# A change to a kernel

A Trainium2 kernel in raw Bass. Each change is traced through the code before it is run; then its result is given, and at the end why.

## The inputs

From the reference program:

~~~python
kernel_name = 'mk_perceiver_d1_seqx_r2_d00bf1'
~~~

The reference program's inputs, by name, type and shape:

~~~text
x: float32 [1, 512, 512]
ctx_1024: float32 [1, 8192, 512]
L0_xattn_Wq: float32 [512, 512]
L0_xattn_bq: float32 [512]
L0_xattn_Wk: float32 [512, 512]
L0_xattn_bk: float32 [512]
L0_xattn_Wv: float32 [512, 512]
L0_xattn_bv: float32 [512]
L0_xattn_Wo: float32 [512, 512]
L0_xattn_bo: float32 [512]
L0_attn_W_Q: float32 [512, 512]
L0_attn_W_K: float32 [512, 512]
L0_attn_W_V: float32 [512, 512]
L0_attn_W_O: float32 [512, 512]
L0_attn_q_ln_w: float32 [32]
L0_attn_q_ln_b: float32 [32]
L0_attn_k_ln_w: float32 [32]
L0_attn_k_ln_b: float32 [32]
L0_attn_sparse_W_V: float32 [16, 32, 128]
L0_attn_sparse_W_O: float32 [16, 128, 32]
L0_ffn_Wg: float32 [512, 8]
L0_ffn_W1: float32 [8, 512, 1024]
L0_ffn_b1: float32 [8, 1024]
L0_ffn_W2: float32 [8, 1024, 512]
L0_ffn_b2: float32 [8, 512]
~~~

## The kernel

This version passes the check below. Parts that the changes do not touch are left out, as marked.

~~~python
from contextlib import ExitStack
import concourse.bass as bass
from concourse import mybir
F32 = mybir.dt.float32
F32R = mybir.dt.float32r
BF16 = mybir.dt.bfloat16
U32 = mybir.dt.uint32
ALU = mybir.AluOpType
ACT = mybir.ActivationFunctionType
AX = mybir.AxisListType
P = 128
D = 512
DC = D // P
N = 512
NT = N // P
# ... lines 16 to 18 left out
KT = CH // P
H = 16
HD = D // H
HG = P // HD
G = H // HG
SCALE = HD ** -0.5
EPS = 1e-5
KEEP = 128
TOPM = 128
E = 8
# ... lines 29 to 31 left out
STK = 3 * HD
SPILL = 7
# ... lines 34 to 36 left out
BLOCKS = NCH // 2
PER_BLOCK = G * NT * 2
ITEMS = ([("k", 0), ("k", 1)]
# ... lines 40 to 42 left out
MROW = STK
class Ctx:
    pass
def f32(ap):
    return ap.bitcast(F32)
def allocators(nc, stack, tag):
    def sb(name, shape, dt=F32):
        return stack.enter_context(nc.sbuf_tensor(f"{tag}_{name}", shape, dt))
    def pb(name, shape, dt=F32):
        return stack.enter_context(nc.psum_tensor(f"{tag}_{name}", shape, dt))
    def sem(name):
        return stack.enter_context(nc.semaphore(f"{tag}_{name}"))
# ... lines 55 to 60 left out
        mm = pe.matmul(out, left, right, start=(n == 0), stop=(n == 3 * len(a) - 1))
# ... lines 62 to 64 left out
    raw = c.raw[i % 2]
# ... lines 66 to 72 left out
    two = slice(2 * w, 2 * w + 2)
# ... lines 74 to 81 left out
        sb, pb, _ = allocators(nc, stack, "prep")
        def sem(name):
            c.spent.append(nc.alloc_semaphore(name=f"prep_{name}"))
            return c.spent[-1]
# ... lines 86 to 88 left out
        std = sb("std", [P, NT])
        rstd = sb("rstd", [P, NT])
        h = sb("h", [P, NT, D])
        hT = sb("hT", [P, DC, N])
        tp = [pb(f"tp{i}", [P, N]) for i in range(2)]
# ... lines 94 to 96 left out
        s_stats, s_var, s_std, s_rstd, s_h = sem("stats"), sem("var"), sem("std"), sem("rstd"), sem("h")
        s_tp, s_hT, s_q, s_qT, s_qhi, s_qlo, s_whi, s_wlo = (
            sem(n) for n in ("tp", "hT", "q", "qT", "qhi", "qlo", "whi", "wlo"))
        block = stack.enter_context(nc.Block())
        @block.sync
        def _(sp):
            def weights(name):
                return c.dram[name].rearrange("(k p) o -> p k o", p=P)
            sp.dma_start(c.x[:, :, :], c.dram["x"].rearrange("(t p) d -> p t d", p=P)).then_inc(x_in, 16)
            sp.dma_start(w_raw["wq"][:, :, :], weights("WqT")).then_inc(wq_in, 16)
            sp.dma_start(c.raw[0][:, :, :], c.dram["ctx"][0]).then_inc(c.ctx_in[0], 16)
            sp.dma_start(w_raw["wk"][:, :, :], weights("WkT")).then_inc(wk_in, 16)
            sp.dma_start(c.raw[1][:, :, :], c.dram["ctx"][1]).then_inc(c.ctx_in[1], 16)
            sp.dma_start(w_raw["wv"][:, :, :], weights("WvT")).then_inc(wv_in, 16)
            for w in range(2):
                store_keys(sp, c, 0, w, 2 * w + 2)
            sp.wait_ge(small_in, 48)
        @block.gpsimd
        def _(pool):
            pool.memset(c.ident[:, :], 0.0).then_inc(s_ident, 1)
            pool.wait_ge(s_ident, 1)
            pool.affine_select(out=c.ident[:, :], in_=c.ident[:, :], compare_op=ALU.not_equal, fill=1.0,
                               base=0, pattern=[[-1, P]], channel_multiplier=1).then_inc(s_ident, 1)
            pool.memset(c.ones[:, :], 1.0).then_inc(s_const, 1)
            pool.wait_ge(s_const, 1)
            split_chunk(pool, c, 0)
            split_chunk(pool, c, 1)
            pool.wait_ge(s_whi, 2)
            pool.tensor_tensor(c.wv_lo[:, :, :], w_raw["wv"][:, :, :], f32(c.wv_hi[:, :, :]), ALU.subtract).then_inc(s_const, 1)
# ... lines 126 to 147 left out
        def _(dve):
            dve.wait_ge(x_in, 16)
            layer_norm(dve, c.x, h, stats, mv, std, rstd, s_stats, s_var, s_std, s_rstd, s_h)
            dve.wait_ge(s_whi, 1)
            dve.tensor_tensor(c.wk_lo[:, :, :], w_raw["wk"][:, :, :], f32(c.wk_hi[:, :, :]), ALU.subtract).then_inc(s_wlo, 1)
            for g in range(G):
                dve.wait_ge(s_qT, g + 1)
                dve.tensor_copy(c.q_hi[:, g, :], h[:, g, :]).then_inc(s_qhi, 1)
                dve.wait_ge(s_qhi, g + 1)
                dve.tensor_tensor(c.q_lo[:, g, :], h[:, g, :], f32(c.q_hi[:, g, :]), ALU.subtract).then_inc(s_qlo, 1)
            for g in range(G):
                dve.wait_ge(c.k_hi_done, g + 1)
                dve.scalar_tensor_tensor(out=c.k_lo[:, g, :], in0=c.proj[g % 2][:, :], scalar=c.bk[:, g:g + 1],
                                         in1=f32(c.k_hi[0][:, g, :]), op0=ALU.add, op1=ALU.subtract).then_inc(c.k_lo_done, 1)
# ... lines 162 to 202 left out
def project_context(nc, c):
# ... lines 204 to 215 left out
        at, end = begun(i), min(begun(i + 1), WHOLE * (len(ITEMS) * KT - FIRST))
# ... lines 217 to 222 left out
    with ExitStack() as stack:
        sb, pb, _ = allocators(nc, stack, "ctx")
        used = []
        def sem(name):
            used.append(nc.alloc_semaphore(name=f"ctx_{name}"))
            return used[-1]
        hi, lo, k_hi, k_lo, proj = c.hi, c.lo, c.k_hi, c.k_lo, c.proj
# ... lines 230 to 233 left out
        best = sb("best", [P, H * NT, BLOCKS])
        dif = pb("dif", [P, 2 * CH])
        tot = [pb(f"tot{i}", [P, 2 * CH]) for i in range(2)]
        s_out, k_hi_done, k_lo_done = c.s_out, c.k_hi_done, c.k_lo_done
        v_done, s_pair, s_dif, s_size, s_tot, s_max, s_best, s_stack = (
            sem(n) for n in ("v_done", "pair", "dif", "size", "tot", "max", "best", "stack"))
# ... lines 240 to 243 left out
        block = stack.enter_context(nc.Block())
# ... lines 245 to 248 left out
        def _(sp):
# ... lines 250 to 259 left out
            for o in range(4 * len(ITEMS)):
# ... lines 261 to 266 left out
                w, two = at // 2, slice(at - 1, at + 1)
# ... lines 268 to 282 left out
        def _(pool):
            def pairs(m):
                pool.wait_ge(k_hi_done, 8 * (m + 1))
                if m >= 2:
                    pool.wait_ge(s_tot, PER_BLOCK * (m - 1))
                even, odd = f32(k_hi[0][:, :, :]), f32(k_hi[1][:, :, :])
                pool.tensor_tensor(k_sum[m % 2][:, :, :], even, odd, ALU.add).then_inc(s_pair, 1)
                pool.tensor_tensor(k_dif[m % 2][:, :, :], even, odd, ALU.subtract).then_inc(s_pair, 1)
            for i in range(2, len(ITEMS)):
                if i % 4 == 2 and i > 2:
                    pairs(i // 4)
                split_chunk(pool, c, i)
        @block.tensor
        def _(pe):
            def project(o, begin, end):
                kind, n = ITEMS[o // 4]
# ... lines 299 to 307 left out
                cols = slice(at * P, at * P + P)
# ... lines 309 to 317 left out
            def scores(i, out, keys, done):
                m, g, t, half = place(i)
                for r in range(2):
                    rows = slice(HD * (2 * half + r), HD * (2 * half + r) + HD)
# ... lines 322 to 345 left out
        def _(act):
            def evacuate(o):
                kind, n = ITEMS[o // 4]
                at, bank = o % 4, proj[o % 2][:, :]
# ... lines 350 to 372 left out
        def _(dve):
            def low(o):
                kind, n = ITEMS[o // 4]
# ... lines 376 to 402 left out
def stack_copies(engine, stacks, part, place, s_copy):
    for j in range(HG):
        src, dst = part[HD * j:HD * j + HD, :, :], stacks[HD * place:HD * place + HD, j::HG, :]
        if engine.engine == mybir.EngineType.SP:
            engine.dma_start(f32(dst), src).then_inc(s_copy, 16)
        elif engine.engine == mybir.EngineType.Activation:
            engine.activation(dst, src, ACT.Copy).then_inc(s_copy, 1)
        else:
            engine.tensor_copy(dst, src).then_inc(s_copy, 1)
def attend_context(nc, c):
    CHUNKS = 3
    PER_G = NCH * KT
    TILES = G * PER_G
    SLOTS = 6
    PAIRS = 3
# ... lines 418 to 426 left out
    with ExitStack() as stack:
        sb, pb, sem = allocators(nc, stack, "att")
        kst = [sb(f"kst{b}", [STK + 2, HG, CH], F32R) for b in range(CHUNKS)]
        val = [sb(f"val{b}", [P, KT, P]) for b in range(CHUNKS)]
        pr = sb("pr", [P, SLOTS, HG, N])
        tot = [sb(f"tot{b}", [P, HG, N]) for b in range(2)]
        rs = sb("rs", [P, N])
        whole = sb("whole", [P, N])
        sc = [pb(f"sc{s}", [P, 2 * N]) for s in range(PAIRS)]
        o, den = pb("o", [P, N]), pb("den", [P, N])
        k_in = [sem(f"k_in{b}") for b in range(CHUNKS)]
        v_in = [sem(f"v_in{b}") for b in range(CHUNKS)]
        s_ones, s_sc, s_exp, s_pv, s_add, s_sum, s_whole = (
            sem(n) for n in ("ones", "sc", "exp", "pv", "add", "sum", "whole"))
        s_rs, s_norm, s_out = sem("rs"), sem("norm"), sem("out")
        s_row = [sem(f"row{half}") for half in range(2)]
        shift_hi = sb("shift_hi", [P, H, NT], F32R)
        stats = sb("stats", [P, NT, 6])
        mv = sb("mv", [P, NT, 2])
        std = sb("std", [P, NT])
        rstd = sb("rstd", [P, NT])
# ... lines 448 to 454 stand in the diff
        s_shift, s_turned = sem("shift"), sem("turned")
        shift = c.yT[:, 0, :].rearrange("p (t w) -> p t w", w=P)
        stage, s_stage = c.yT[:, 1, :], sem("stage")
        parts = shift.rearrange("p t (j w) -> p j t w", w=HD)
        def turn(pe, out):
            for t in range(NT):
                mm = pe.transpose(out[:, t * P:(t + 1) * P], shift[:, t, :], c.ident[:, :])
            mm.then_inc(s_turned, 1)
        def take_row(engine, h, bank, done):
            j = h % HG
            src, dst = bank[HD * j:HD * j + 2, 0:N], c.stacks[MROW:MROW + 2, h, :]
            if engine.engine == mybir.EngineType.Activation:
                engine.activation(dst, src, ACT.Copy).then_inc(done, 1)
            else:
                engine.tensor_copy(dst, src).then_inc(done, 1)
        def weigh(engine, g):
# ... lines 471 to 492 stand in the diff
                pool.memset(f32(kst[b][MROW:MROW + 2, :, :]), 1.0).then_inc(s_ones, 1)
            pool.wait_ge(s_ones, CHUNKS)
            pool.wait_ge(bo_in, 16)
            for t in range(NT):
                pool.tensor_tensor(c.x[:, t, :], c.x[:, t, :], c.yT[:, 2, :], ALU.add).then_inc(s_bo, 1)
            pool.wait_ge(s_bo, NT)
            for g in range(G - 1):
                if g:
                    pool.wait_ge(s_out, g)
                pool.wait_ge(s_stage, g + 1)
                for h in range(HG * (g + 1), HG * (g + 2)):
                    take_row(pool, h, stage, s_row[0])
                    pool.wait_ge(s_row[0], HG // 2 + h - HG + 1)
# ... lines 506 to 513 stand in the diff
                g, chunk, b = m // NCH, m % NCH, m % CHUNKS
                if m >= CHUNKS:
                    sp.wait_ge(s_sc, 2 * KT * (m - CHUNKS + 1))
                for row, part in ((0, 0), (1, 1), (2, 0)):
                    sp.dma_start(f32(kst[b][HD * row:HD * row + HD, :, :]),
                                 c.k_dram[chunk, g, part].rearrange("(j d) k -> d j k", j=HG)).then_inc(k_in[b], 16)
                if m >= CHUNKS:
                    sp.wait_ge(s_pv, KT * (m - CHUNKS + 1))
                sp.dma_start(val[b][:, :, :], c.v_dram[chunk, g]).then_inc(v_in[b], 16)
                if m == NCH // 2:
                    sp.dma_start(c.yT[:, 2, :], c.dram["bo"].broadcast_to([P, D])).then_inc(bo_in, 16)
                    load_affine(sp, c)
                if NCH <= m < NCH + 2 * len(SELF_WEIGHTS) and m % 2:
                    load_self_weight(sp, c, m // 2 - NCH // 2)
                if m == 2 * NCH:
# ... lines 529 to 535 stand in the diff
            pe.wait_ge(s_shift, 4)
            turn(pe, sc[0])
            pe.wait_ge(s_ones, CHUNKS)
            for half in range(2):
                pe.wait_ge(s_row[half], HG // 2)
            def scores(pair):
                T, s = divmod(pair, 2)
# ... lines 543 to 545 left out
                if T % PER_G == 0 and s == 0 and T:
                    pe.wait_ge(s_row[0], HG // 2 + HG * (T // PER_G))
                if pair >= PAIRS:
                    pe.wait_ge(s_exp, pair - PAIRS + 1)
                for r in range(2):
                    j = 2 * s + r
                    mm = pe.matmul(sc[pair % PAIRS][:, r * N:(r + 1) * N], kst[m % CHUNKS][:, j, at:at + P],
# ... lines 553 to 566 left out
            def sums(b):
                last = (starts + [TILES])[b + 1] - 1
# ... lines 569 to 613 left out
        def _(act):
# ... lines 615 to 617 left out
            for T in range(TILES):
# ... lines 619 to 621 left out
                for s in range(2):
                    act.wait_ge(s_sc, 2 * T + s + 1)
                    act.activation(pr[:, T % SLOTS, 2 * s:2 * s + 2, :],
                                   sc[(2 * T + s) % PAIRS][:, :].rearrange("p (j q) -> p j q", j=2), ACT.Exp,
                                   scale=SCALE).then_inc(s_exp, 1)
# ... lines 627 to 638 left out
        def _(dve):
            def shifts(g):
                heads = slice(HG * g, HG * g + HG)
# ... lines 642 to 652 left out
            def add(T):
# ... lines 654 to 715 left out
def add_and_normalise(nc, c, name, srcT, w, w_in, hT, h):
    with ExitStack() as stack:
        sb, pb, sem = allocators(nc, stack, name)
        stats = sb("stats", [P, NT, 6])
        mv = sb("mv", [P, NT, 2])
        std = sb("std", [P, NT])
        rstd = sb("rstd", [P, NT])
        acc = [pb(f"acc{t}", [P, D]) for t in range(NT)]
        tp = pb("tp", [P, DC, N])
        s_mm, s_x, s_stats, s_var, s_std, s_h, s_tp, s_hT = (
            sem(n) for n in ("mm", "x", "stats", "var", "std", "h", "tp", "hT"))
        block = stack.enter_context(nc.Block())
        @block.tensor
        def _(pe):
            pe.wait_ge(w_in, 16)
            for t in range(NT):
                for k in range(DC):
                    mm = pe.matmul(acc[t][:, :], srcT[:, k, t * P:(t + 1) * P], w[:, k, :],
                                   start=(k == 0), stop=(k == DC - 1))
                mm.then_inc(s_mm, 1)
            for t in range(NT):
                pe.wait_ge(s_h, t + 1)
                for k in range(DC):
                    mm = pe.transpose(tp[:, k, t * P:(t + 1) * P], h[:, t, k * P:(k + 1) * P], c.ident[:, :])
            mm.then_inc(s_tp, 1)
# ... lines 741 to 762 left out
        def _(act):
            for t in range(NT):
                act.wait_ge(s_var, t + 1)
                act.activation(std[:, t:t + 1], std[:, t:t + 1], ACT.Sqrt).then_inc(s_std, 1)
            act.wait_ge(s_tp, 1)
            for k in range(DC // 2, DC):
                act.activation(hT[:, k, :], tp[:, k, :], ACT.Copy).then_inc(s_hT, 1)
            act.wait_ge(s_hT, DC // 2)
# ... lines 771 to 774 left out
def add_up(pool, out, src, room, s_add, done):
    half = src.shape[-1] // 2
    pool.tensor_tensor(room[:, :, 0:half], src[:, :, 0:half], src[:, :, half:], ALU.add).then_inc(s_add, 1)
    while half > 1:
        half, done = half // 2, done + 1
        pool.wait_ge(s_add, done)
        dst = room[:, :, 0:half] if half > 1 else out.unsqueeze(2)
        pool.tensor_tensor(dst, room[:, :, 0:half], room[:, :, half:2 * half], ALU.add).then_inc(s_add, 1)
    return done + 1
def load_mixing(sp, c, s_mm):
    wv, wo = mixing_parts(c)
    for j in range(HG):
        sp.dma_start(wv[HD * j:HD * j + HD, :, :], c.dram["spVT"]).then_inc(c.mix_in, 16)
    sp.wait_ge(s_mm, NT)
    for i in range(2):
        part = c.dram["spOT"][:, HD // 2 * i:HD // 2 * i + HD // 2, :]
        for j in range(2 * HG):
            sp.dma_start(wo[i][H * j:H * j + H, :, :], part).then_inc(c.mix_in, 16)
SELF_WEIGHTS = ("sWqT", "sWkT", "sWvT", "sWoT")
def load_self_weight(sp, c, n):
    w, s_in = ((c.swqT, c.sq_in), (c.swkT, c.sk_in), (c.swvT, c.sv_in), (c.swoT, c.so_in))[n]
    sp.dma_start(w[:, :, :], c.dram[SELF_WEIGHTS[n]].rearrange("(k p) o -> p k o", p=P)).then_inc(s_in, 16)
def load_affine(sp, c):
    for j in range(HG):
        sp.dma_start(c.aff[HD * j:HD * j + HD, :], c.dram["affine"]).then_inc(c.aff_in, 16)
def self_projections(nc, c):
# ... lines 801 to 842 stand in the diff
                for k in range(DC):
                    mm = pe.matmul(out[:, :], c.hT[:, k, t * P:(t + 1) * P], w[:, k, :],
                                   start=(k == 0), stop=(k == DC - 1))
                return mm
# ... lines 847 to 859 stand in the diff
                    pe.wait_ge(c.sk_in, 16)
# ... lines 861 to 936 stand in the diff
        s_v, s_val, s_om, s_bv, s_bo = (sem(n) for n in ("v", "val", "om", "bv", "bo"))
        rs = sb("rs", [P, N])
        held = sb("held", [P, 2, N])
        s_take = sem("take")
        full = [pb(f"full{i}", [P, N]) for i in range(2)]
        rows = pb("rows", [P, N])
# ... lines 943 to 983 stand in the diff
                    at = slice(HD * j, HD * j + HD)
                    pe.matmul(o[at, :], c.sval[:, u, P * g + HD * j:P * g + HD * j + HD], pr[:, T % 2, j, :],
                              start=(u == 0), stop=(u == NT - 1))
                for j in range(HG):
# ... lines 988 to 1000 stand in the diff
                if i % NT == NT - 1 and (i + LEAD) // NT <= H:
                    turn((i + LEAD) // NT - 1)
                if i % STEPS == 0:
                    pe.wait_ge(s_row, HG * (i // STEPS + 1))
                scores(i)
                if i % HG == HG - 1 and i >= 2 * HG - 1:
                    weighted(i // HG - 1)
            weighted(G * NT - 1)
        @block.scalar
# ... lines 1010 to 1023 stand in the diff
                    act.wait_ge(s_pv, T - 1)
                act.wait_ge(s_sc, i + 1)
                act.activation(pr[:, T % 2, i % HG, :], sc[i % 3][:, :], ACT.Exp, scale=SCALE).then_inc(s_exp, 1)
                if i % NT == NT - 1 and (i + LEAD) // NT <= H:
                    to_rows((i + LEAD) // NT - 1)
        @block.gpsimd
        def _(pool):
# ... lines 1031 to 1033 left out
            done = add_up(pool, om[:, 0:HD // 2], wo[0], room, s_om, 0)
            pool.wait_ge(s_om, done)
            done = add_up(pool, om[:, HD // 2:], wo[1], room, s_om, done)
            pool.wait_ge(s_om, done)
            done = add_up(pool, vm[:, :], wv, room, s_om, done)
            pool.wait_ge(s_om, done)
            pool.tensor_scalar(om[:, :], om[:, :], 1.0 / TOPM, None, ALU.mult).then_inc(s_om, 1)
            pool.wait_ge(s_om, done + 1)
            pool.wait_ge(s_bv, 1)
            for j in range(HG):
                rows_ = slice(HD * j, HD * j + HD)
                pool.tensor_scalar(c.mix_bv[rows_, H * j:H * j + H], vm[rows_, :], 1.0 / TOPM, None, ALU.mult).then_inc(s_bv, 1)
                pool.wait_ge(s_bv, 2 + j)
            bo = c.mix_bo
            for half in range(2):
                rows_ = slice(64 * half, 64 * half + 64)
                pool.tensor_copy(bo[rows_, :, :], om[rows_, :].unsqueeze(1).broadcast_to([64, HG, HD])).then_inc(s_bo, 1)
                pool.wait_ge(s_bo, 3 * half + 1)
                pool.affine_select(out=bo[rows_, :, :], in_=bo[rows_, :, :], compare_op=ALU.is_ge, fill=0.0, base=0,
                                   pattern=[[-H, HG], [0, HD]], channel_multiplier=1).then_inc(s_bo, 1)
                pool.wait_ge(s_bo, 3 * half + 2)
                pool.affine_select(out=bo[rows_, :, :], in_=bo[rows_, :, :], compare_op=ALU.is_ge, fill=0.0, base=H - 1,
                                   pattern=[[H, HG], [0, HD]], channel_multiplier=-1).then_inc(s_bo, 1)
# ... lines 1057 to 1104 stand in the diff
        blank = sb("blank", [P, D])
        flat = sb("flat", [P, G, N])
        z = sb("z", [P, 2, N])
        left = sb("left", [P, 2, N])
        top = sb("top", [P, 2, 8])
# ... lines 1110 to 1112 left out
        s_zp, s_z, s_zs, s_y, s_yT = (sem(n) for n in ("zp", "z", "zs", "y", "yT"))
        s_top, s_left, s_flat_act, s_flat_dve = sem("top"), sem("left"), sem("flat_act"), sem("flat_dve")
        s_blank, s_wiped = sem("blank"), sem("wiped")
        block = stack.enter_context(nc.Block())
        def regroup(j, i):
            rows_per_block = N // H
            dst = flat[HD * i:HD * i + HD, :, :].rearrange("d b (t g j) -> d b t g j", g=G, j=HG)[:, :, :, :, j]
            src = c.aoT[HD * j:HD * j + HD, :, :].rearrange("d g (b i t) -> d b i t g", i=HG, t=rows_per_block)[:, :, i, :, :]
# ... lines 1121 to 1137 left out
        def _(pool):
            pool.memset(blank[:, :], 0.0).then_inc(s_blank, 1)
# ... lines 1140 to 1165 left out
        def _(pe):
            pe.wait_ge(s_flat_act, HG * HG // 2)
            pe.wait_ge(s_flat_dve, HG * HG // 2)
            for g in range(G):
                mm = pe.matmul(zp[g // 2][64 * (g % 2):64 * (g % 2) + 64, :], c.mix_bv[:, :], flat[:, g, :], start=True, stop=True)
                if g % 2:
                    mm.then_inc(s_zp, 1)
            for g in range(G):
                pe.wait_ge(s_zs, g // 2 + 1)
                rows = slice(64 * (g % 2), 64 * (g % 2) + 64)
                pe.matmul(yp[g][:, :], c.mix_bo[rows, :, :].rearrange("p j d -> p (j d)"), zs[rows, g // 2, :],
                          start=True, stop=True).then_inc(s_y, 1)
        @block.scalar
        def _(act):
            for j in range(HG // 2):
                for i in range(HG):
                    dst, src = regroup(j, i)
                    act.activation(dst, src, ACT.Copy).then_inc(s_flat_act, 1)
        @block.scalar
        def _(act):
            for g in range(G):
                act.wait_ge(s_y, g + 1)
                act.activation(c.yT[:, g, :], yp[g][:, :], ACT.Copy).then_inc(s_yT, 1)
            act.wait_ge(s_yT, G)
def route(nc, c):
    with ExitStack() as stack:
        sb, pb, sem = allocators(nc, stack, "rt")
        iota = sb("iota", [P, E])
        turn = sb("turn", [P, SPILL])
        earlier = sb("earlier", [P, P])
# ... lines 1196 to 1207 left out
        two = sb("two", [P, NT])
# ... lines 1209 to 1213 left out
        place = sb("place", [P, NT, E])
# ... lines 1215 to 1220 left out
        tp = pb("tp", [P, N])
        s_lg, s_step, s_exp, s_set, s_mask, s_rank, s_score, s_tp, s_scT = (
            sem(n) for n in ("lg", "step", "exp", "set", "mask", "rank", "score", "tp", "scT"))
        s_sub, s_slot, s_owner = sem("sub"), sem("slot"), sem("owner")
        block = stack.enter_context(nc.Block())
        @block.gpsimd
        def _(pool):
            pool.iota(iota[:, :], pattern=[[1, E]], base=0, channel_multiplier=0,
                      allow_small_or_imprecise_dtypes=True).then_inc(s_set, 1)
            pool.iota(turn[:, :], pattern=[[1, SPILL]], base=0, channel_multiplier=0,
                      allow_small_or_imprecise_dtypes=True).then_inc(s_set, 1)
            pool.memset(every[:, :], 1.0).then_inc(s_set, 1)
            pool.iota(c.number[:, :], pattern=[[1, P]], base=0, channel_multiplier=0,
                      allow_small_or_imprecise_dtypes=True).then_inc(s_set, 1)
            pool.wait_ge(s_set, 4)
            pool.affine_select(out=earlier[:, :], in_=every[:, :], compare_op=ALU.is_gt, fill=0.0,
                               base=0, pattern=[[1, P]], channel_multiplier=-1).then_inc(s_set, 1)
# ... lines 1238 to 1257 left out
        def _(act):
            act.wait_ge(s_sub, 1)
            act.activation(ex[:, :, :], ex[:, :, :], ACT.Exp).then_inc(s_exp, 1)
            act.wait_ge(s_tp, 1)
            act.activation(c.scT[:, :], tp[0:E, :], ACT.Copy).then_inc(s_scT, 1)
            act.wait_ge(s_scT, 1)
        @block.vector
        def _(dve):
# ... lines 1266 to 1271 left out
            def wide(ap, n=E):
                return ap.unsqueeze(2).broadcast_to([P, NT, n])
# ... lines 1274 to 1328 left out
    TILES = E + SPILL
    KEPT = TILES - 2
    with ExitStack() as stack:
        sb, pb, sem = allocators(nc, stack, "ex")
        w1, w2 = c.w1, c.w2
        room = f32(c.stacks[:, :, :])
# ... lines 1335 to 1347 left out
        bias = [yp[0][:, :], yp[1][:, :], *halves]
        last = [*halves, tx[:, :, :].rearrange("p k q -> p (k q)"), spare[:, :]]
        s_own, s_bias, s_plus, s_step, s_part, s_turn, s_back, s_last, s_full = (
            sem(n) for n in ("own", "bias", "plus", "step", "part", "turn", "back", "last", "full"))
# ... lines 1352 to 1356 left out
        block = stack.enter_context(nc.Block())
        @block.sync
        def _(sp):
            def rows(tau):
                if tau >= XIN:
                    sp.wait_ge(s_tx, tau - XIN + 1)
                sp.dma_start(xin[tau % XIN], c.rows_dram[tau * P:tau * P + P, :]).then_inc(x_in[tau % XIN], 16)
# ... lines 1364 to 1560 left out
def perceiver_layer(nc, dram):
# ... lines 1562 to 1567 left out
    with ExitStack() as whole:
        sb, pb, sem = allocators(nc, whole, "g")
        c.ident = sb("ident", [P, P])
        c.ones = sb("ones", [P, HD])
        c.x = sb("x", [P, NT, D])
        c.hT = sb("hT", [P, DC, N])
        c.bq, c.bk, c.bv = sb("bq", [P, DC]), sb("bk", [P, DC]), sb("bv", [P, DC])
        c.neg = sb("neg", [P, H, NT])
        c.stacks = sb("stacks", [P, H, N], F32R)
# ... lines 1577 to 1592 left out
                sem(n) for n in ("hi", "lo", "out", "k_hi_done", "k_lo_done"))
            prepare(nc, c)
            project_context(nc, c)
        with ExitStack() as own:
            sb, pb, sem = allocators(nc, own, "o")
            c.swoT = sb("swoT", [P, DC, D])
            c.aoT = sb("aoT", [P, G, N])
            c.yT = sb("yT", [P, G, N])
            c.mix_bv, c.mix_bo = sb("mix_bv", [P, HG * H]), sb("mix_bo", [P, HG, HD])
            c.mix_in = sem("mix_in")
            c.wo_in, c.sq_in, c.sk_in, c.sv_in, c.so_in, c.aff_in = (
                sem(n) for n in ("wo_in", "sq_in", "sk_in", "sv_in", "so_in", "aff_in"))
            with ExitStack() as attention:
                sb, pb, sem = allocators(nc, attention, "a")
                c.swqT, c.swkT, c.swvT = (sb(n, [P, DC, D]) for n in ("swqT", "swkT", "swvT"))
                c.aff = sb("aff", [P, 4])
                c.woT = sb("woT", [P, DC, D])
# ... lines 1610 to 1615 stand in the diff
                sb, pb, sem = allocators(nc, ffn, "m")
                c.w1 = [sb(f"w1_{b}", [P, DC, FF]) for b in range(AHEAD)]
                c.w2 = [sb(f"w2_{b}", [P, FC, D]) for b in range(AHEAD)]
                c.in1 = [sem(f"in1_{b}") for b in range(AHEAD)]
                c.in2 = [sem(f"in2_{b}") for b in range(AHEAD)]
                c.wg = sb("wg", [P, DC, E])
                c.b1 = sb("b1", [P, FC, E])
                c.b2 = sb("b2", [E, D])
                c.gate_in = sem("gate_in")
                sparse_mix(nc, c)
                c.h = sb("h", [P, NT, D])
                add_and_normalise(nc, c, "so", c.yT, c.swoT, c.so_in, c.hT, h=c.h)
# ... lines 1628 to 1633 left out
                c.s_spread = sem("spread")
                route(nc, c)
                experts(nc, c)
def kernel(**inputs):
# ... lines 1638 to 1660 left out
    dram = {n: nc.dram_tensor(f"in_{n}", v.shape, _mybir.dt.from_np(v.dtype), kind="ExternalInput").ap()
            for n, v in arrays.items()}
    dram["out"] = nc.dram_tensor("out_0", (N, D), F32, kind="ExternalOutput").ap()
# ... lines 1664 to 1666 left out
~~~

## The check

Each version is built for the chip and then run in the instruction-level simulator with its race detector on. The run must end, and the outputs must be finite and agree with the reference within bounds. A version can fail by a data race, a semaphore race, a deadlock, NaN or inf, wrong values, a read of memory that it has not written, or a refusal by the build. The simulator fills memory that was never written with NaN and refuses most reads of bytes that still belong to an earlier tile. The race detector takes semaphore waits and drains, with what follows from them, as order. Queue order serves between TensorE's matmuls and transposes, except in the row-tile case below; on another engine it does not order a compute instruction's write after an earlier compute instruction's read, whatever the distance. It also counts as data races, when nothing orders them, two engines on one PSUM bank and 32-partition quadrant, reads included; two matmuls from different row tiles of one tiling mode into one bank and quadrant; and two Pool instructions in which different Q7 cores both read or both write the same 16 partitions, the cores being counted from each operand's start partition. A wait on an engine's compute instruction covers its earlier compute instructions. Most reads of SBUF or PSUM bytes last written under another tensor's name are refused, padding included.

## Change 1, to the kernel above

~~~diff
--- before.py
+++ after.py
@@ -448,7 +448,7 @@
         xh = pr[:, (TILES - 2) % SLOTS - 2, :, :]
         banks = [sc[(2 * TILES - n) % PAIRS][:, half * N:(half + 1) * N] for n in (3, 2, 1) for half in range(2)]
         acc, tp = banks[0:NT], banks[NT:] + [o[:, :], den[:, :]]
-        s_bo, bo_in, s_mean = sem("bo"), sem("bo_in"), sem("mean")
+        s_bo, bo_in = sem("bo"), sem("bo_in")
         s_mm, s_x, s_stats, s_rstd, s_var, s_std, s_h, s_tp, s_hT = (
             sem(n) for n in ("mm", "x", "stats", "rstd", "var", "std", "h", "tp", "hT"))
         block = stack.enter_context(nc.Block())
@@ -471,22 +471,6 @@
             engine.tensor_tensor(c.aoT[:, g, :], whole[:, :], rs[:, :], ALU.mult).then_inc(s_norm, 1)
             engine.wait_ge(s_norm, g + 1)
             engine.tensor_scalar(c.aoT[:, g, :], c.aoT[:, g, :], c.bv[:, g:g + 1], None, ALU.add).then_inc(s_out, 1)
-        def centre(pool, n):
-            w = (c.swqT, c.swkT)[n][:, :, :].rearrange("p k (h d) -> p k h d", d=HD)
-            pool.wait_ge((c.sq_in, c.sk_in)[n], 16)
-            pool.wait_ge(s_out, n + 2)
-            done = 7 * DC * n
-            for k in range(DC):
-                room = c.yT[:, 3, 0:D // 2].rearrange("p (h d) -> p h d", h=H)
-                mean = c.yT[:, 3, D // 2:D // 2 + H]
-                done = add_up(pool, mean, w[:, k, :, :], room, s_mean, done)
-                pool.wait_ge(s_mean, done)
-                pool.tensor_scalar(mean, mean, 1.0 / HD, None, ALU.mult).then_inc(s_mean, 1)
-                pool.wait_ge(s_mean, done + 1)
-                pool.tensor_tensor(w[:, k, :, :], w[:, k, :, :], mean.unsqueeze(2).broadcast_to([P, H, HD]),
-                                   ALU.subtract).then_inc(s_mean, 1)
-                done += 2
-                pool.wait_ge(s_mean, done)
         @block.gpsimd
         def _(pool):
             for b in range(CHUNKS):
@@ -506,8 +490,6 @@
                 pool.wait_ge(s_rs, g + 1)
                 pool.wait_ge(s_whole, g + 1)
                 weigh(pool, g)
-                if g:
-                    centre(pool, g - 1)
         @block.sync
         def _(sp):
             for m in range(G * NCH):
@@ -529,7 +511,6 @@
                     sp.dma_start(c.woT[:, :, :], c.dram["WoT"].rearrange("(k p) o -> p k o", p=P)).then_inc(c.wo_in, 16)
             sp.wait_ge(s_row[0], HG // 2 + HG * (G - 1))
             sp.wait_ge(s_bo, NT)
-            sp.wait_ge(s_mean, 2 * 7 * DC)
             load_mixing(sp, c, s_mm)
         @block.tensor
         def _(pe):
@@ -801,42 +782,33 @@
     TILES = 2 * NT
     with ExitStack() as stack:
         sb, pb, sem = allocators(nc, stack, "sp")
-        spread = sb("spread", [P, TILES, H])
-        std = sb("std", [P, TILES, H])
-        rstd = sb("rstd", [P, TILES, H])
-        sq = sb("sq", [P, 2, D])
-        nrm = sb("nrm", [P, 2, D])
+        total = sb("total", [P, TILES, H])
+        mean = sb("mean", [P, 2, H])
+        spread = sb("spread", [P, 2, H])
+        std = sb("std", [P, 2, H])
+        rstd = sb("rstd", [P, 2, H])
+        cen = sb("cen", [P, 3, D])
+        sq = sb("sq", [P, D])
         full = sb("full", [P, 2, G, P])
-        hi = [sb(f"hi{n}", [P, G, N], F32R) for n in range(2)]
-        lo = [sb(f"lo{n}", [P, G, N], F32R) for n in range(2)]
+        hi, lo = c.own_hi, c.own_lo
         raw = [pb(f"raw{n}", [P, D]) for n in range(TILES)]
-        s_raw, s_sq, s_spread, s_var, s_std, s_rstd, s_nrm, s_tp, s_full, s_hi, s_lo, s_v, s_val, s_ones = (
-            sem(n) for n in ("raw", "sq", "spread", "var", "std", "rstd", "nrm", "tp", "full", "hi", "lo", "v", "val", "ones"))
-        s_copy_dve, s_copy_dma = sem("copy_dve"), sem("copy_dma")
+        s_raw, s_total, s_mean, s_cen, s_sq, s_spread, s_var, s_std, s_rstd, s_nrm, s_tp, s_full, s_hi, s_lo, s_v, s_ones = (
+            sem(n) for n in ("raw", "total", "mean", "cen", "sq", "spread", "var", "std", "rstd", "nrm", "tp", "full", "hi",
+                             "lo", "v", "ones"))
+        s_last, s_val = sem("last"), sem("val")
         nc.clear_and_free_semaphores(c.spent)
         block = stack.enter_context(nc.Block())
-        HALF = N // 2
-        STACKS = ((c.stacks, (0, 1), 2), (c.skst, (0, 2), 1))
         def heads(ap):
             return ap.rearrange("p (h d) -> p h d", d=HD)
         def wide(ap):
             return ap.unsqueeze(2).broadcast_to([P, H, HD])
-        def rows(n, place, j, cols):
-            return STACKS[n][0][HD * place:HD * place + HD, j::HG, cols]
         @block.sync
         def _(sp):
-            def copies(n, part, place, cols):
-                for j in range(HG):
-                    sp.dma_start(f32(rows(n, place, j, cols)), f32(part[HD * j:HD * j + HD, :, cols])).then_inc(s_copy_dma, 16)
-            for n, cols, done in ((0, slice(0, N), NT), (1, slice(0, HALF), NT + NT // 2), (1, slice(HALF, N), TILES)):
-                _, places, place = STACKS[n]
-                sp.wait_ge(s_hi, done)
-                for at in places:
-                    if not (n and at == 0 and done == TILES):
-                        copies(n, hi[n], at, cols)
-                sp.wait_ge(s_lo, done)
-                copies(n, lo[n], place, cols)
-            sp.wait_ge(s_copy_dma, 16 * HG * 8)
+            sp.wait_ge(s_hi, NT)
+            for place in (0, 1):
+                stack_copies(sp, c.stacks, f32(hi[0][:, :, :]), place, c.s_copy)
+            sp.wait_ge(s_lo, NT)
+            stack_copies(sp, c.stacks, f32(lo[0]), 2, c.s_copy)
         @block.tensor
         def _(pe):
             def project(out, w, t):
@@ -847,13 +819,8 @@
             def turn(n):
                 pe.wait_ge(s_nrm, n + 1)
                 for g in range(G):
-                    mm = pe.transpose(raw[n][:, g * P:(g + 1) * P], nrm[:, n % 2, g * P:(g + 1) * P], c.ident[:, :])
+                    mm = pe.transpose(raw[n][:, g * P:(g + 1) * P], cen[:, n % 3, g * P:(g + 1) * P], c.ident[:, :])
                 mm.then_inc(s_tp, 1)
-            def values(t):
-                if t == 0:
-                    pe.wait_ge(c.sv_in, 16)
-                pe.wait_ge(s_full, t + 1)
-                project(raw[t], c.swvT, t).then_inc(s_v, 1)
             pe.wait_ge(c.sq_in, 16)
             for n in range(TILES):
                 if n == NT:
@@ -861,76 +828,108 @@
                 project(raw[n], c.swkT if n >= NT else c.swqT, n % NT).then_inc(s_raw, 1)
                 if n >= 2:
                     turn(n - 2)
+            pe.wait_ge(c.sv_in, 16)
+            pe.wait_ge(s_hi, 1)
+            pe.wait_ge(s_full, 1)
+            project(raw[0], c.swvT, 0).then_inc(s_v, 1)
             turn(TILES - 2)
-            values(0)
             turn(TILES - 1)
-            values(1)
         @block.vector
         def _(dve):
-            def split(n):
-                kind, t = divmod(n, NT)
-                at = slice(t * P, t * P + P)
-                dve.wait_ge(s_full, n + 1)
-                dve.tensor_copy(hi[kind][:, :, at], full[:, n % 2, :, :]).then_inc(s_hi, 1)
-                dve.wait_ge(s_hi, n + 1)
-                dve.tensor_tensor(lo[kind][:, :, at], full[:, n % 2, :, :], f32(hi[kind][:, :, at]), ALU.subtract).then_inc(s_lo, 1)
-            for n in range(TILES):
+            def spreads(n):
                 dve.wait_ge(s_sq, n + 1)
-                dve.tensor_reduce(spread[:, n, :], heads(sq[:, n % 2, :]), AX.X, ALU.add).then_inc(s_spread, 1)
+                dve.tensor_reduce(spread[:, n % 2, :], heads(sq[:, :]), AX.X, ALU.add).then_inc(s_spread, 1)
                 dve.wait_ge(s_spread, n + 1)
-                dve.tensor_scalar(std[:, n, :], spread[:, n, :], 1.0 / HD, EPS, ALU.mult, ALU.add).then_inc(s_var, 1)
-                if 3 <= n < TILES - 1:
-                    split(n - 3)
+                if n >= 2:
+                    dve.wait_ge(s_rstd, n - 1)
+                dve.tensor_scalar(std[:, n % 2, :], spread[:, n % 2, :], 1.0 / HD, EPS, ALU.mult, ALU.add).then_inc(s_var, 1)
+            def centre(n):
+                dve.wait_ge(s_raw, n + 1)
+                dve.tensor_reduce(total[:, n, :], heads(raw[n][:, :]), AX.X, ALU.add).then_inc(s_total, 1)
+                dve.wait_ge(s_total, n + 1)
+                dve.tensor_scalar(mean[:, n % 2, :], total[:, n, :], 1.0 / HD, None, ALU.mult).then_inc(s_mean, 1)
+                if n >= 3:
+                    dve.wait_ge(s_tp, n - 2)
+                dve.wait_ge(s_mean, n + 1)
+                dve.tensor_tensor(heads(cen[:, n % 3, :]), heads(raw[n][:, :]), wide(mean[:, n % 2, :]),
+                                  ALU.subtract).then_inc(s_cen, 1)
+            def scale(n):
                 dve.wait_ge(s_std, n + 1)
-                dve.reciprocal(rstd[:, n, :], std[:, n, :]).then_inc(s_rstd, 1)
-                if n >= 2:
-                    dve.wait_ge(s_tp, n - 1)
+                dve.reciprocal(rstd[:, n % 2, :], std[:, n % 2, :]).then_inc(s_rstd, 1)
                 dve.wait_ge(s_rstd, n + 1)
-                dve.tensor_tensor(heads(nrm[:, n % 2, :]), heads(raw[n][:, :]), wide(rstd[:, n, :]), ALU.mult).then_inc(s_nrm, 1)
-            for n in range(TILES - 4, TILES):
-                split(n)
-            for j in range(HG):
-                dve.tensor_copy(rows(1, 0, j, slice(HALF, N)), f32(hi[1][HD * j:HD * j + HD, :, HALF:])).then_inc(s_copy_dve, 1)
-            dve.wait_ge(s_copy_dve, HG)
+                dve.tensor_tensor(heads(cen[:, n % 3, :]), heads(cen[:, n % 3, :]), wide(rstd[:, n % 2, :]),
+                                  ALU.mult).then_inc(s_nrm, 1)
+            centre(0)
+            for n in range(1, TILES):
+                spreads(n - 1)
+                centre(n)
+                scale(n - 1)
+            spreads(TILES - 1)
+            scale(TILES - 1)
+            n = TILES - 1
+            dve.wait_ge(s_tp, n + 1)
+            dve.wait_ge(s_lo, n - 1)
+            dve.tensor_scalar(full[:, n % 2, :, :], raw[n][:, :].rearrange("p (g q) -> p g q", g=G), c.aff[:, 2:3], c.aff[:, 3:4],
+                              ALU.mult, ALU.add).then_inc(s_last, 1)
+            dve.wait_ge(s_last, 1)
+            dve.wait_ge(s_hi, n + 1)
+            dve.tensor_tensor(lo[1][:, :, N - P:], full[:, n % 2, :, :], f32(hi[1][:, :, N - P:]), ALU.subtract).then_inc(s_last, 1)
+            dve.wait_ge(s_last, 2)
         @block.scalar
         def _(act):
+            def root(n):
+                act.wait_ge(s_var, n + 1)
+                act.activation(std[:, n % 2, :], std[:, n % 2, :], ACT.Sqrt).then_inc(s_std, 1)
+            def square(n):
+                if n >= 1:
+                    act.wait_ge(s_spread, n)
+                act.wait_ge(s_cen, n + 1)
+                act.activation(sq[:, :], cen[:, n % 3, :], ACT.Square).then_inc(s_sq, 1)
             def affine(n):
-                col = 2 * (n // NT)
+                kind, t = divmod(n, NT)
+                col = 2 * kind
                 act.wait_ge(s_tp, n + 1)
-                if n >= 2:
-                    act.wait_ge(s_lo, n - 1)
-                act.activation(full[:, n % 2, :, :], raw[n][:, :].rearrange("p (g q) -> p g q", g=G), ACT.Identity,
-                               scale=c.aff[:, col:col + 1], bias=c.aff[:, col + 1:col + 2]).then_inc(s_full, 1)
-            def values(t):
-                act.wait_ge(s_v, t + 1)
-                act.activation(c.sval[:, t, :], raw[t][:, :], ACT.Copy).then_inc(s_val, 1)
+                src = raw[n][:, :].rearrange("p (g q) -> p g q", g=G)
+                act.activation(hi[kind][:, :, t * P:t * P + P], src, ACT.Identity,
+                               scale=c.aff[:, col:col + 1], bias=c.aff[:, col + 1:col + 2]).then_inc(s_hi, 1)
+                if n < TILES - 1:
+                    if n >= 2:
+                        act.wait_ge(s_lo, n - 1)
+                    act.activation(full[:, n % 2, :, :], src, ACT.Identity,
+                                   scale=c.aff[:, col:col + 1], bias=c.aff[:, col + 1:col + 2]).then_inc(s_full, 1)
             act.wait_ge(c.aff_in, 16 * HG)
             for n in range(TILES):
-                act.wait_ge(s_raw, n + 1)
+                if n:
+                    root(n - 1)
+                square(n)
                 if n >= 2:
-                    act.wait_ge(s_spread, n - 1)
-                act.activation(sq[:, n % 2, :], raw[n][:, :], ACT.Square).then_inc(s_sq, 1)
-                if n >= 3:
-                    affine(n - 3)
-                act.wait_ge(s_var, n + 1)
-                act.activation(std[:, n, :], std[:, n, :], ACT.Sqrt).then_inc(s_std, 1)
-            for n in range(TILES - 3, TILES):
-                affine(n)
-            for t in range(NT // 2):
-                values(t)
-            act.wait_ge(s_val, NT // 2)
+                    affine(n - 2)
+            root(TILES - 1)
+            affine(TILES - 2)
+            act.wait_ge(s_v, 1)
+            act.activation(c.sval[:, 0, :], raw[0][:, :], ACT.Copy).then_inc(s_val, 1)
+            affine(TILES - 1)
+            act.wait_ge(s_hi, TILES)
+            act.wait_ge(s_val, 1)
         @block.gpsimd
         def _(pool):
             pool.memset(f32(c.skst[MROW:MROW + 2, :, :]), 1.0).then_inc(s_ones, 1)
             pool.wait_ge(s_ones, 1)
+            for n in range(TILES - 1):
+                kind, t = divmod(n, NT)
+                at = slice(t * P, t * P + P)
+                pool.wait_ge(s_hi, n + 1)
+                pool.wait_ge(s_full, n + 1)
+                pool.tensor_tensor(lo[kind][:, :, at], full[:, n % 2, :, :], f32(hi[kind][:, :, at]), ALU.subtract).then_inc(s_lo, 1)
+                pool.wait_ge(s_lo, n + 1)
 def self_attend(nc, c):
     STEPS = HG * NT
     LEAD = STEPS + NT
     with ExitStack() as stack:
         sb, pb, sem = allocators(nc, stack, "sa")
-        shift = sb("shift", [P, MROW + 2 * H * NT])
-        shift_hi = sb("shift_hi", [P, H * NT], F32R)
-        pr = sb("pr", [P, 2, HG, N])
+        shift = sb("shift", [P, MROW + H * NT])
+        pr = c.own_pr
+        hi, lo = c.own_hi, c.own_lo
         room = sb("room", [P, H, TOPM // 2])
         vm = sb("vm", [P, H])
         om = sb("om", [P, HD])
@@ -943,41 +942,50 @@
         sc = [pb(f"sc{i}", [P, N]) for i in range(3)]
         o = pb("o", [P, N])
         den = pb("den", [P, N])
-        s_full, s_max, s_set, s_hi, s_parts, s_t, s_row, s_sc, s_exp, s_pv, s_rs, s_out = (
-            sem(n) for n in ("full", "max", "set", "hi", "parts", "t", "row", "sc", "exp", "pv", "rs", "out"))
+        s_full, s_max, s_set, s_parts, s_t, s_row, s_sc, s_exp, s_pv, s_rs, s_out = (
+            sem(n) for n in ("full", "max", "set", "parts", "t", "row", "sc", "exp", "pv", "rs", "out"))
         block = stack.enter_context(nc.Block())
+        PIECES = 4
+        COLS = N // PIECES
+        @block.sync
+        def _(sp):
+            for place in (0, 2):
+                stack_copies(sp, c.skst, f32(hi[1][:, :, :]), place, c.s_copy)
+            stack_copies(sp, c.skst, f32(lo[1]), 1, c.s_copy)
+            sp.wait_ge(c.s_copy, 16 * 2 * 3 * HG)
         @block.tensor
         def _(pe):
-            def values(t, bank):
-                for k in range(DC):
-                    mm = pe.matmul(bank[:, :], c.hT[:, k, t * P:(t + 1) * P], c.swvT[:, k, :],
-                                   start=(k == 0), stop=(k == DC - 1))
-                mm.then_inc(s_v, 1)
+            def value_product(n):
+                t, k = 1 + n // DC, n % DC
+                mm = pe.matmul(sc[t - 1][:, :], c.hT[:, k, t * P:(t + 1) * P], c.swvT[:, k, :],
+                               start=(k == 0), stop=(k == DC - 1))
+                if k == DC - 1:
+                    mm.then_inc(s_v, 1)
             def whole(i):
                 if i >= 2:
                     pe.wait_ge(s_max, i - 1)
                 h, t = divmod(i, NT)
-                pe.matmul(full[i % 2][:, :], c.stacks[0:STK, h, t * P:(t + 1) * P], c.skst[0:STK, h, :],
+                g, j = divmod(h, HG)
+                at = slice(HD * j, HD * j + HD)
+                pe.matmul(full[i % 2][:, :], hi[0][at, g, t * P:(t + 1) * P], hi[1][at, g, :],
                           start=True, stop=True).then_inc(s_full, 1)
             def turn(h):
-                pe.wait_ge(s_parts, 2 * h + 2)
+                pe.wait_ge(s_parts, h + 1)
                 if h >= 1:
                     pe.wait_ge(s_row, h)
                 for t in range(NT):
                     i = h * NT + t
-                    mm = pe.transpose(rows[0:MROW + 2, t * P:(t + 1) * P], shift[:, 2 * i:2 * i + MROW + 2], c.ident[:, :])
+                    mm = pe.transpose(rows[0:MROW + 1, t * P:(t + 1) * P], shift[:, i:i + MROW + 1], c.ident[:, :])
                 mm.then_inc(s_t, 1)
             def scores(i):
                 g, u, j = i // STEPS, i // HG % NT, i % HG
                 if i >= 3:
                     pe.wait_ge(s_exp, i - 2)
-                pe.matmul(sc[i % 3][:, :], c.skst[:, HG * g + j, u * P:(u + 1) * P],
-                          c.stacks[0:STK + 2, HG * g + j, :], start=True, stop=True).then_inc(s_sc, 1)
+                pe.matmul(sc[i % 3][:, :], c.skst[0:STK + 1, HG * g + j, u * P:(u + 1) * P],
+                          c.stacks[0:STK + 1, HG * g + j, :], start=True, stop=True).then_inc(s_sc, 1)
             def weighted(T):
                 g, u = divmod(T, NT)
                 pe.wait_ge(s_exp, HG * T + HG)
-                if T == 0:
-                    pe.wait_ge(s_val, NT // 2)
                 if u == 0 and g >= 1:
                     pe.wait_ge(s_take, 2 * g)
                 for j in range(HG):
@@ -988,13 +996,16 @@
                     at = slice(HD * j, HD * j + HD)
                     mm = pe.matmul(den[at, :], c.ones[:, :], pr[:, T % 2, j, :], start=(u == 0), stop=(u == NT - 1))
                 mm.then_inc(s_pv, 1)
-            pe.wait_ge(s_set, 1)
             for i in range(LEAD):
                 whole(i)
+                if i == 0:
+                    pe.wait_ge(s_set, 1)
                 if i % NT == NT - 1 and i > NT:
                     turn(i // NT - 1)
-                if i in (HG, 2 * HG):
-                    values(NT // 2 + i // HG - 1, (o, den)[i // HG - 1])
+                if 1 <= i <= DC * (NT - 1):
+                    value_product(i - 1)
+            pe.wait_ge(s_val, NT - 1)
+            pe.wait_ge(c.s_copy, 16 * 2 * 3 * HG)
             for i in range(STEPS * G):
                 if i + LEAD < STEPS * G:
                     whole(i + LEAD)
@@ -1010,14 +1021,14 @@
         def _(act):
             def to_rows(h):
                 act.wait_ge(s_t, h + 1)
-                act.activation(c.stacks[MROW:MROW + 2, h, :], rows[MROW:MROW + 2, :], ACT.Copy).then_inc(s_row, 1)
-            def values(n, bank):
-                act.wait_ge(s_v, n + 1)
-                act.activation(c.sval[:, NT // 2 + n, :], bank[:, :], ACT.Copy).then_inc(s_val, 1)
+                act.activation(c.stacks[MROW:MROW + 1, h, :], rows[MROW:MROW + 1, :], ACT.Copy).then_inc(s_row, 1)
+            def values(t):
+                act.wait_ge(s_v, t)
+                act.activation(c.sval[:, t, :], sc[t - 1][:, :], ACT.Copy).then_inc(s_val, 1)
             for h in range(HG):
+                if h:
+                    values(h)
                 to_rows(h)
-                if h < NT // 2:
-                    values(h, (o, den)[h])
             for i in range(STEPS * G):
                 T = i // HG
                 if i % HG == 0 and T >= 2:
@@ -1057,48 +1068,46 @@
                 pool.wait_ge(s_bo, 3 * half + 3)
         @block.vector
         def _(dve):
-            parts = shift[:, MROW:].rearrange("p (i two) -> p i two", two=2)
             dve.memset(shift[:, 0:MROW], 0.0).then_inc(s_set, 1)
-            def normalise(g):
-                if g == 0:
-                    dve.wait_ge(s_om, 7)
+            def normalise(g, piece):
+                at = slice(COLS * piece, COLS * piece + COLS)
                 if g < G - 1:
-                    total, values = held[:, 0, :], held[:, 1, :]
+                    total, values = held[:, 0, at], held[:, 1, at]
                     dve.wait_ge(s_take, 2 * g + 2)
                 else:
-                    total, values = den[:, :], o[:, :]
+                    total, values = den[:, at], o[:, at]
                     dve.wait_ge(s_pv, NT * G)
+                if g == 0 and piece == 0:
+                    dve.wait_ge(s_om, 7)
                 if g >= 1:
-                    dve.wait_ge(s_out, g)
-                dve.reciprocal(rs[:, :], total).then_inc(s_rs, 1)
-                dve.wait_ge(s_rs, g + 1)
-                dve.tensor_tensor(c.aoT[:, g, :], values, rs[:, :], ALU.mult).then_inc(s_out, 1)
+                    dve.wait_ge(s_out, PIECES * (g - 1) + piece + 1)
+                dve.reciprocal(rs[:, at], total).then_inc(s_rs, 1)
+                dve.wait_ge(s_rs, PIECES * g + piece + 1)
+                dve.tensor_tensor(c.aoT[:, g, at], values, rs[:, at], ALU.mult).then_inc(s_out, 1)
             def take(g):
                 dve.wait_ge(s_pv, NT * (g + 1))
                 if g >= 1:
-                    dve.wait_ge(s_out, g)
+                    dve.wait_ge(s_out, PIECES * g)
                 for n, bank in enumerate((den, o)):
                     dve.tensor_copy(held[:, n, :], bank[:, :]).then_inc(s_take, 1)
+            later = [(g, piece) for g in range(G) for piece in range(PIECES)]
             for h in range(H):
                 for i in range(NT * h, NT * h + NT):
                     dve.wait_ge(s_full, i + 1)
                     dve.tensor_reduce(c.neg[:, h, i % NT:i % NT + 1], full[i % 2][:, :], AX.X, ALU.max).then_inc(s_max, 1)
                     if i % STEPS == HG * 2 and i // STEPS >= 2:
                         take(i // STEPS - 2)
-                at = slice(NT * h, NT * h + NT)
-                best = c.neg[:, h, :]
+                at = slice(MROW + NT * h, MROW + NT * h + NT)
                 dve.wait_ge(s_max, NT * (h + 1))
-                dve.tensor_scalar(shift_hi[:, at], best, -1.0, None, ALU.mult).then_inc(s_hi, 1)
-                dve.wait_ge(s_hi, h + 1)
-                dve.tensor_copy(parts[:, at, 0], f32(shift_hi[:, at])).then_inc(s_parts, 1)
-                dve.scalar_tensor_tensor(out=parts[:, at, 1], in0=best, scalar=-1.0, in1=f32(shift_hi[:, at]),
-                                         op0=ALU.mult, op1=ALU.subtract).then_inc(s_parts, 1)
-                if h % HG == 3 and h // HG >= 2:
-                    normalise(h // HG - 2)
+                dve.tensor_scalar(shift[:, at], c.neg[:, h, :], -1.0, None, ALU.mult).then_inc(s_parts, 1)
+                if h >= 2 * HG + 2:
+                    normalise(*later.pop(0))
+            while later[0][0] < G - 2:
+                normalise(*later.pop(0))
             take(G - 2)
-            for g in (G - 2, G - 1):
-                normalise(g)
-            dve.wait_ge(s_out, G)
+            for g, piece in later:
+                normalise(g, piece)
+            dve.wait_ge(s_out, PIECES * G)
 def sparse_mix(nc, c):
     with ExitStack() as stack:
         sb, pb, sem = allocators(nc, stack, "mix")
@@ -1610,6 +1619,10 @@
                 attend_context(nc, c)
                 c.skst = sb("skst", [STK + 2, H, N], F32R)
                 c.sval = sb("sval", [P, NT, D])
+                c.own_hi = [sb(f"own_hi{n}", [P, G, N], F32R) for n in range(2)]
+                c.own_pr = sb("own_pr", [P, 2, HG, N])
+                c.own_lo = [c.own_pr[:, n, :, :] for n in range(2)]
+                c.s_copy = sem("copy")
                 self_projections(nc, c)
                 self_attend(nc, c)
             with ExitStack() as ffn:
~~~

### Trace

**1. Hunks.** Constants: NT=4, H=16, HD=32, HG=4, G=4, TILES=8, STEPS=16, LEAD=20, MROW=96.
- `attend_context`: `s_mean`, `centre`, its call and `sp.wait_ge(s_mean, ...)` are removed.
- `self_projections` buffers: `total`, `mean`, `cen` (3 slots), one `sq`; `hi`, `lo` move to `c`.
- Its SP: 12 DMAs into `c.stacks` on `c.s_copy`.
- Its PE: transposes read `cen`; only value tile 0 remains, into `raw[0]`.
- Its DVE: `centre`, `spreads`, `scale`, and a tail that reads `raw[7]`.
- Its ACT: `affine` writes `hi` and `full`; for n=7 only `hi`.
- Its Pool: `lo` for n=0..6.
- `self_attend`: `pr = c.own_pr`; SP fills `c.skst`; `whole` reads `hi`; one shift row; values into `sc[0..2]`; `normalise` in 4 pieces.
- `perceiver_layer`: `own_hi`, `own_pr`, `own_lo` (views of `own_pr`), `s_copy`.

**2. Removed `centre`.** It carried waits on `sq_in`, `sk_in`, `s_out`, `s_mean`. PE still has `pe.wait_ge(c.sq_in, 16)` and `pe.wait_ge(c.sk_in, 16)` before it reads the weights. The `s_mean` wait guarded `centre`'s own scratch in `c.yT[:, 3]`, which nothing uses now. Centring each head's output equals centring the weight columns, since the projection is linear.

**3. Space.** Per partition in KiB: `stacks` 32, `skst` 32, `own_hi` 16, `own_pr` 16, three weights 24, and `x`, `hT`, `swoT`, `aoT`, `yT`, `woT`, `sval` 56: 176. `self_projections` adds `cen` 6, `sq` 2, `full` 4 (188); `self_attend` adds `room` 4, `rs` 2, `held` 4 (186), plus small tensors. Both are some 20 KiB under 208. Lines 1577 to 1592 are left out. The PSUM allocations are unchanged.

**4. Does the projection pipeline stall?** DVE runs centre(0), then spreads(n-1), centre(n), scale(n-1). centre(3) waits `s_tp` 1, which is turn(0), issued after project(2) and needing `s_nrm` 1 from scale(0), earlier on DVE. ACT at n=2 runs root(1), square(2), affine(0); affine(0) needs the same turn(0). centre(7) waits `s_tp` 5, turn(4), issued after project(6). PE's `s_hi` 1 and `s_full` 1 come from affine(0). Every wait points to earlier work, so no cycle forms.

**5. Slot reuse on DVE, write after read.**
- `mean[:, n % 2]`: read in centre(n-2). spreads(n-1) waits `s_sq` n, and square(n-1) waited `s_cen` n. Ordered.
- `spread[:, n % 2]`: scale(n-2) waited `s_std` n-1, which follows `s_var` n-1, the reader.
- `std`: `dve.wait_ge(s_rstd, n - 1)` covers the reciprocal of n-2.
- `rstd[:, 1]` at n=7 is read by the multiply of n=5. scale(6) waits `s_rstd` 7, the reciprocal issued after that multiply, and such a wait covers earlier instructions.
- `cen[:, n % 3]`: `dve.wait_ge(s_tp, n - 2)` covers turn(n-3). The in-place multiply follows `s_sq` n+1, so Square has read the slot.
- `sq`: `act.wait_ge(s_spread, n)` closes the single buffer.

**6. `full`, `hi`, `lo`.** affine(n) waits `s_lo` n-1 before rewriting `full[:, n % 2]`; Pool's trip n-2 gives that value. The DVE tail writes `full[:, 1]` after `s_lo` 6, Pool's trip 5, the last reader. It reads `hi[1][:, :, 384:]` after `s_hi` 8. Pool touches SBUF only, all operands from partition 0, with a wait after each instruction. SP waits `s_hi` 4 and `s_lo` 4 for kind 0; each semaphore has one incrementing engine. DVE's read of `c.aff` follows `aff_in` through `s_sq`.

**7. Banks `raw[0..6]`.** For each: PE project (`s_raw`), DVE reads in centre(n), PE transposes after `s_nrm` n+1, ACT reads twice after `s_tp` n+1. For `raw[0]`, the value product follows `s_hi` 1 and `s_full` 1, and ACT's copy follows `s_v` 1. One engine holds the bank at a time.

**8. Bank `raw[7]`: are its two readers ordered?** After turn(7), `s_tp` is 8. ACT's affine(7) runs `act.wait_ge(s_tp, n + 1)` and then `act.activation(hi[kind][...], src, ...)` with `src = raw[7]`, all 128 partitions. DVE's tail runs `dve.wait_ge(s_tp, n + 1)`, `dve.wait_ge(s_lo, n - 1)`, then `dve.tensor_scalar(full[:, n % 2, :, :], raw[n][:, :]...).then_inc(s_last, 1)`.

ACT before DVE? `s_lo` 6 follows `s_hi` 6 and `s_full` 6, which are affine(5). `dve.wait_ge(s_hi, n + 1)` stands after the `tensor_scalar`, in front of the subtraction only.

DVE before ACT? ACT's tail waits up to affine(7)'s read are `s_var` 8, `s_tp` 7, `s_lo` 5, `s_v` 1, `s_tp` 8. The latest DVE instruction these reach is scale(7), through `s_nrm` 8. `s_last` is waited on by DVE alone.

Both reads are released by the same increment and nothing orders them. The Trainium skill, page "PSUM — Partial Sum Buffer", states that two engines on one bank and quadrant collide, a ScalarE read against a VectorE read included. The check counts this pair as a data race.

**9. `s_copy` and the alias of `lo` with `pr`.** Twelve DMAs in each function give 24 × 16 = 384 = `16 * 2 * 3 * HG`; both waits ask for the full count. `lo` is a view of `own_pr`, so the name is the same. The first Exp into `pr` waits `s_sc` 1, and scores(0) follows `pe.wait_ge(c.s_copy, ...)`, so the DMA reads of `lo` are over. The DMAs write rows 0:96; `to_rows` writes row 96.

**10. `whole` across row tiles.** i=3 uses rows 0:32 into `full[1]`; i=5 uses rows 32:64 into the same bank. whole(5) waits `s_max` 4, the reduce of i=3, which waited `s_full` 4. i=4 goes to the other bank. The row tiles 0, 32, 64, 96 are legal starts, and the wait separates the writers.

**11. Values and turns.** i=1..12 gives n=0..11, t=1..3, banks `sc[0..2]`, with `s_v` increments at i=4, 8, 12. Turns come at i=7, 11, 15, 19. ACT alternates to_rows(0), values(1), to_rows(1), through to_rows(3), each satisfiable in that order. `pe.wait_ge(s_val, NT - 1)` frees `sc` before scores(0). turn(15)'s last transpose reads `shift[:, 63:160]` of 160 columns, written up to `s_parts` 16. The shift is one number per query and head, so its rounding cancels in the softmax.

**12. `normalise`.** h=10..15 pops (0,0)..(0,3), (1,0), (1,1). take(0) is at i=40 (h=10); take(1) at i=56 (h=14) waits `s_out` 4, reached at h=13. The `while` pops (1,2), (1,3); take(2) waits `s_out` 8. The last piece (3,3) waits `s_out` 12 and `s_rs` 16, and the total is 16. The counts agree.

**13. Weighing.** Steps 2 to 7 and 9 to 12 close on printed waits, and the space sum leaves room. Step 8 stays open: ACT and DVE read bank `raw[7]` with no semaphore path in either direction, on every schedule, at the end of `self_projections` and before anything in `self_attend`. The run is expected to stop there on a PSUM bank conflict reported as a data race.

Verdict before the run: it fails with a data race (chance of passing: 6 in 100).

### Result

The version failed with a data race.

~~~text
PsumBankConflict: PSUM bank conflict (core 0): DVE READ(sp_raw7) and the earlier Activation READ(sp_raw7) both use PSUM bank 7, partitions 0-31, and nothing orders them: the earlier instruction is Activation instruction #952 and engine DVE is only synchronized with Activation instructions through #948.
Prior Instruction I-12636 : ACT Activation wait:S[sp_tp]>=8 out=[dt.float32r@a_own_hi1_set+384:[[2048, 128], [512, 4], [1, 128]]] in=[dt.float32@sp_raw7_set:[[512, 128], [1, 512]], dt.float32@a_aff_set+3:[[4, 128], [1, 1]], dt.float32@a_aff_set+2:[[4, 128], [1, 1]], 0] func=ActivationFunctionType.Identity  update:S[sp_hi]++1
Current Instruction I-12560 : DVE TensorScalarPtr wait:S[sp_lo]>=6 out=[dt.float32@sp_full_set+512:[[1024, 128], [1, 512]]] in=[dt.float32@sp_raw7_set:[[512, 128], [1, 512]], dt.float32@a_aff_set+2:[[4, 128], [1, 1]], dt.float32@a_aff_set+3:[[4, 128], [1, 1]]] op0=AluOpType.mult reverse0=False op1=AluOpType.add reverse1=False apply_transpose=False is_tensor_scalar_addr=False is_scalar_tensor_tensor=False is_tensor_tensor_scan=False negate_second_output=False  update:S[sp_last]++1
~~~

## Trying a fix

Step 8 found this: Activation instruction #952 is affine(7)'s read of `sp_raw7`, and DVE, synchronized only through #948, reads bank 7 after `s_lo` 6. A repair must put affine(7)'s `s_hi` 8 before that DVE read; moving the existing wait does so.

~~~diff
--- before.py
+++ after.py
@@ -870,8 +870,8 @@
             dve.wait_ge(s_tp, n + 1)
             dve.wait_ge(s_lo, n - 1)
+            dve.wait_ge(s_hi, n + 1)
             dve.tensor_scalar(full[:, n % 2, :, :], raw[n][:, :].rearrange("p (g q) -> p g q", g=G), c.aff[:, 2:3], c.aff[:, 3:4],
                               ALU.mult, ALU.add).then_inc(s_last, 1)
             dve.wait_ge(s_last, 1)
-            dve.wait_ge(s_hi, n + 1)
             dve.tensor_tensor(lo[1][:, :, N - P:], full[:, n % 2, :, :], f32(hi[1][:, :, N - P:]), ALU.subtract).then_inc(s_last, 1)
             dve.wait_ge(s_last, 2)
~~~

The count `s_hi` 8 is given by the completed ACT read of `raw[7]`, so the `tensor_scalar` follows it. No cycle arises: affine(7) needs `s_tp` 8 and `s_v` 1, neither of which needs `s_last`. The subtraction still stands behind the moved wait, and no count or space changes. The remaining risk lies in `self_attend`, which the failing run never reached, though its printed waits close. Chance of passing: 88 in 100.

The patched version passed the check.

The run confirms that the patched kernel meets the whole check; it was not run on a chip. The patch cures the fault by ordering VectorE's read of `raw[7]` after ScalarE's. It gives up the overlap of those two reads, and the change keeps all its parts. ScalarE's affine(7) could instead wait for `s_last` 1 before its read; no run tested that. So "must" in the text before the patch is too strict: either order of the two reads would serve.

## Why change 1 failed

The rule comes from the Trainium skill, page "PSUM — Partial Sum Buffer": two engines on one bank and quadrant collide, even when both only read.

In the kernel before the change, VectorE read `raw[n]` before `s_nrm` and ScalarE's `affine` read it after `s_tp`, so the transposes separated them.

A chip could be harmed too (not run): by that page overlapping reads raise `PSUM_COLLISION` and mostly return wrong data, and nothing in the failing version keeps them apart.

The trace in hindsight. Step 8 decided it. Step 2 says of `c.yT[:, 3]` that nothing uses it now. That is false, since `act.activation(c.yT[:, g, :], yp[g][:, :], ACT.Copy)` in `sparse_mix` writes it for g = 3; it does no harm, since the removed `centre` no longer touches that memory. A detail of step 6 is false too: it says of Pool "all operands from partition 0", yet `pool.memset(f32(c.skst[MROW:MROW + 2, :, :]), 1.0)` starts at partition 96. It does no harm, since `pool.wait_ge(s_ones, 1)` follows it.

Two steps leaned on unprinted material. Step 3 took 208 KiB as the limit and could not add the left-out allocations; the run reaching simulation shows that the space sufficed. Step 2 did not see the left-out lines of `attend_context`, nor `mixing_parts`, which names the memory that `load_mixing` fills behind the removed wait. The patched version differs only in where VectorE's tail waits for `s_hi` 8, so in the simulator it bears out the conclusions of steps 2, 4 to 7 and 9 to 12, the single shift row included. The trace named no second fault.

To carry over. When ScalarE and VectorE both access one PSUM bank and quadrant, reads included, check that a chain of waits, direct or through other engines, puts one access after the other has completed. A wait that both make on the producer's semaphore orders each after the producer, but not one after the other.
